# A change to a kernel

A Trainium2 kernel in raw Bass. Each change is traced through the code before it is run; then its result is given, and at the end why.

## The inputs

From the reference program:

~~~python
kernel_name = 'mk_seq_postln_d2_jaxref_r4_2c34e3'
~~~

The reference program's inputs, by name, type and shape:

~~~text
L0_attn_X: float32 [4, 1024, 256]
L0_attn_W_Q: float32 [8, 256, 32]
L0_attn_W_K: float32 [8, 256, 32]
L0_attn_W_V: float32 [8, 256, 32]
L0_attn_W_G: float32 [256, 256]
L0_attn_W_O: float32 [256, 256]
L0_attn_gn_weight: float32 [256]
L0_attn_gn_bias: float32 [256]
L0_ffn_w1_w: float32 [1024, 256]
L0_ffn_w1_s: float32 [1024]
L0_ffn_w2_w: float32 [1024, 256]
L0_ffn_w2_s: float32 [1024]
L0_ffn_h1_w: float32 [1024, 1024]
L0_ffn_h1_s: float32 [1024]
L0_ffn_h2_w: float32 [1024, 1024]
L0_ffn_h2_s: float32 [1024]
L0_ffn_w3_w: float32 [256, 1024]
L0_ffn_w3_s: float32 [256]
L1_attn_W_k: float32 [256, 256]
L1_attn_W_v: float32 [256, 256]
L1_attn_W_q: float32 [256, 256]
L1_ffn_W_r: float32 [256, 256]
L1_ffn_W_k: float32 [256, 256]
L1_ffn_W_v: float32 [256, 256]
L1_ffn_mu_r: float32 [256]
L1_ffn_mu_k: float32 [256]
~~~

## The kernel

This version passes the check below. Parts that the changes do not touch are left out, as marked.

~~~python
from contextlib import ExitStack
import concourse.bass as bass
from concourse import mybir
F32 = mybir.dt.float32
F32R = mybir.dt.float32r
I32 = mybir.dt.int32
ALU = mybir.AluOpType
ACT = mybir.ActivationFunctionType
AX_X = mybir.AxisListType.X
P = 128
BATCH, LENGTH, DIM = 4, 1024, 256
HEADS, HEAD = 8, 32
GROUPS, PER_GROUP = 2, 4
CHUNKS = LENGTH // P
KD = DIM // P
HID = 1024
KH = HID // P
NB, BS = 32, 8
HALF = NB // 2
TOK = BATCH * P
EPS = 1e-5
COL_W1, COL_W2 = 0, KD * HID
# ... lines 23 to 25 left out
FFN_COLS = COL_W3 + KH * DIM
RING = 4
LOOKS = 6
LOOK_STEP = 3752
LOOK_COLS = FFN_COLS - (LOOKS - 1) * LOOK_STEP
class Steps:
    def __init__(self, eng, sem, per_chunk):
        self.eng, self.sem, self.per_chunk = eng, sem, per_chunk
    def begin(self, c):
        self.c, self.k = c, 0
    def done(self, ins):
        ins.then_inc(self.sem, 1)
        self.k += 1
    def wait(self):
        self.eng.wait_ge(self.sem, self.c * self.per_chunk + self.k)
    def end(self):
        assert self.k == self.per_chunk, (self.k, self.per_chunk)
def build(nc, xT_d, x_d, rope_d, causal_d, ident_d, decay_d, wa_d, wo_d, gnw_d, gnb_d,
# ... lines 44 to 46 left out
    def sb(ctx, name, shape, dtype=F32):
        return ctx.enter_context(nc.sbuf_tensor(name, shape, dtype))
    def sem(ctx, name):
        return ctx.enter_context(nc.semaphore(name))
    with top:
        bank = [top.enter_context(nc.psum_tensor(f"bank{n}", [P, 512], F32)) for n in range(8)]
# ... lines 53 to 103 left out
        with ExitStack() as ctx:
# ... lines 105 to 169 left out
            N_GN = 7
            N_CONST = 7
# ... lines 172 to 185 left out
                def loads(c):
                    sp.wait_ge(proj_done, c * BATCH)
                    sp.dma_start(xT[:], xT_d[:, :, :, bass.ts(c, P)]).then_inc(xT_in, 16)
                    sp.wait_ge(rope_done, c * BATCH)
                    sp.dma_start(rope[:], rope_d[bass.ds(c, 1)].rearrange("o p a d -> (o p) a d")).then_inc(rope_in, 16)
                def loads_late(c):
                    sp.wait_ge(r1_done, c * 2)
                    sp.dma_start(xtok[:], x_rows(c)).then_inc(xtok_in, 16)
                    sp.wait_ge(ln1_done, c)
                    sp.dma_start(x1_rows(c - 1), r1[:]).then_inc(x1_out, 16)
                def x_rows(c):
                    return x_view[:, bass.ds(c, 1)].rearrange("p o b d -> p (o b) d")
                def x1_rows(c):
                    return x1_d[bass.ds(c, 1)].rearrange("o p b d -> (o p) b d")
# ... lines 200 to 205 left out
                def look_at(c):
                    if not isinstance(c, int):
                        sp.wait_ge(low_added, c - 1)
                    sp.dma_start(look[:], ffn_d[:, bass.ds((c - 1) * LOOK_STEP, LOOK_COLS)]).then_inc(look_in, 16)
# ... lines 210 to 226 left out
            def _(pe):
                pe.wait_ge(const_in, 16 * N_CONST)
                def project(c, b):
# ... lines 230 to 240 left out
                    ins.then_inc(proj_done, 1)
                def turn(c, b, first):
                    pe.wait_ge(rope_done, c * BATCH + b + 1)
                    if not first and b >= 2:
                        pe.wait_ge(r1_done, c * 2 + b - 3)
                    for t in range(4):
                        ins = nc.tensor.transpose(bank[4 + b][:, t * P:t * P + P],
                                                  qk[:, b, t * P:t * P + P], ident[:])
                    ins.then_inc(t_done, 1)
# ... lines 250 to 296 left out
                def body(c, last=False):
                    scores(c, 0)
                    if not last:
                        project(c + 1, 0)
                    outputs(c, 0)
                    outputs(c, 1)
                    scores(c, 1)
                    if not last:
                        project(c + 1, 1)
                    outputs(c, 2)
                    outputs(c, 3)
                    if not last:
                        project(c + 1, 2)
                        project(c + 1, 3)
                    out_product(c)
                    if not last:
                        for b in range(BATCH):
                            turn(c + 1, b, False)
# ... lines 315 to 324 left out
            def _(act):
                def value_gate(c, b, parity, first):
                    act.wait_ge(proj_done, c * BATCH + b + 1)
                    if not first:
                        act.wait_ge(y_done, (c - 1) * BATCH + b + 1)
                    nc.scalar.copy(v[:, b, :], bank[1][:, 0:DIM]).then_inc(v_done, 1)
                    nc.scalar.activation(gate[:, parity, b, :], bank[1][:, DIM:2 * DIM], ACT.Tanh,
                                         scale=0.5).then_inc(tanh_done, 1)
                def square(c, b):
                    act.wait_ge(centre_done, c * BATCH + b + 1)
                    nc.scalar.activation(ysq[:, b, :], y[:, b, :], ACT.Square).then_inc(ysq_done, 1)
                def z_transposed(c):
                    for k in range(KD):
                        act.wait_ge(zt_ps, c * 2 + k + 1)
                        nc.scalar.copy(zT[:, k, :], bank[4 + k][:]).then_inc(zT_done, 1)
                def turned_out(c):
                    for b in range(BATCH):
                        act.wait_ge(t_done, c * BATCH + b + 1)
                        nc.scalar.copy(qkT[:, b, :, :], bank[4 + b][:].rearrange("p (t n) -> p t n", t=4)
                                       ).then_inc(qkT_done, 1)
                def add_low_bits(c):
                    act.wait_ge(low_bits, c)
                    nc.scalar.activation(look[:], look[:].bitcast(I32), ACT.Copy,
                                         accum_out=low_sum[:, bass.ds(c, 1)]).then_inc(low_added, 1)
                def body(c, parity, last=False):
                    nxt = 1 - parity
                    if not last:
                        value_gate(c + 1, 0, nxt, False)
                    square(c, 0)
                    square(c, 1)
                    if not last:
                        value_gate(c + 1, 1, nxt, False)
                    square(c, 2)
                    square(c, 3)
                    if not last:
                        value_gate(c + 1, 2, nxt, False)
                        value_gate(c + 1, 3, nxt, False)
                    z_transposed(c)
                    if not last:
                        turned_out(c + 1)
                    if not (isinstance(c, int)):
                        add_low_bits(c)
# ... lines 367 to 378 left out
                def body(c):
                    pool.wait_ge(gn_ve, c + 1)
                    nc.gpsimd.tensor_tensor(rgn[:].rearrange("p b h -> p (b h)"), var[:].rearrange("p b h -> p (b h)"),
                                            inv_pow[:, 0:BATCH * HEADS], ALU.pow).then_inc(gn_rstd, 1)
                    pool.wait_ge(ve1, c + 1)
                    nc.gpsimd.tensor_tensor(rstd1[:], mv1[:, :, 1], inv_pow[:, 0:BATCH], ALU.pow).then_inc(rs1, 1)
# ... lines 385 to 390 left out
            def _(dve):
# ... lines 392 to 394 left out
                steps = Steps(dve, gn_steps, N_GN)
                def rotate(c, b, parity, first):
                    if b == 0:
                        dve.wait_ge(rope_in, (c + 1) * 16)
# ... lines 399 to 413 left out
                def masked(c, r):
                    dve.wait_ge(scores_done, c * 2 + r + 1)
                    for j in range(PER_GROUP):
                        nc.vector.tensor_tensor(
                            probs[:, j, :, :, :].rearrange("p b g n -> p (b g) n"),
                            bank[4 + j][:].rearrange("p (x n) -> p x n", n=P),
                            causal[:].unsqueeze(1).broadcast_to([P, 4, P]), ALU.mult).then_inc(probs_done, 1)
# ... lines 421 to 436 left out
                def variance(c):
                    dve.wait_ge(ysq_done, c * BATCH + BATCH)
                    vflat = var[:].rearrange("p b h -> p (b h)")
                    steps.done(nc.vector.tensor_reduce(vflat, ysq[:].rearrange("p b (h e) -> p (b h) e", e=HEAD),
                                                       AX_X, ALU.add))
                    steps.wait()
                    nc.vector.tensor_scalar(vflat, vflat, 1.0 / HEAD, EPS, ALU.mult, ALU.add).then_inc(gn_ve, 1)
                def gated(c, parity):
# ... lines 445 to 456 left out
                    nc.vector.scalar_tensor_tensor(out=y[:].rearrange("p b d -> p (b d)"),
                                                   in0=gate[:, parity, :, :].rearrange("p b d -> p (b d)"), scalar=0.5,
                                                   in1=y[:].rearrange("p b d -> p (b d)"), op0=ALU.mult,
                                                   op1=ALU.mult).then_inc(z_done, 1)
                def residual(c, first):
                    dve.wait_ge(xtok_in, (c + 1) * 16)
                    if not first:
# ... lines 464 to 471 left out
                    steps.end()
                def body(c, parity, first=False, last=False):
                    steps.begin(c)
                    masked(c, 0)
                    if not last:
                        rotate(c + 1, 0, 1 - parity, False)
                    collect(c, 0)
                    collect(c, 1)
                    masked(c, 1)
                    if not last:
                        rotate(c + 1, 1, 1 - parity, False)
                    collect(c, 2)
                    collect(c, 3)
                    variance(c)
                    if not last:
                        rotate(c + 1, 2, 1 - parity, False)
                    gated(c, parity)
                    if not last:
                        rotate(c + 1, 3, 1 - parity, False)
                    if not isinstance(c, int):
                        dve.wait_ge(look_in, c * 16)
                        w = look[:].bitcast(I32)
                        nc.vector.tensor_scalar(w, w, 0xFFF, None, ALU.bitwise_and).then_inc(low_bits, 1)
                    residual(c, first)
# ... lines 496 to 507 left out
        def shared(ctx):
            t = {}
            for name, shape in (
                    ("x1in", [P, BATCH, DIM]),
                    ("x1res", [P, BATCH, DIM]),
                    ("wide_a", [P, KD, TOK]),
                    ("wide_b", [P, KD, TOK]),
                    ("x2", [P, BATCH, DIM]),
                    ("x2res", [P, BATCH, DIM]),
                    ("kvq", [P, BATCH, 3 * DIM]),
                    ("S", [P, NB, BS, BS]),
                    ("tmp", [P, NB, BS, BS]),
                    ("norm", [P, BATCH, NB]),
                    ("root", [P, BATCH, NB]),
# ... lines 522 to 531 left out
            made.append(t)
            return t
        made = []
        with ExitStack() as ctx:
# ... lines 536 to 545 left out
        with ExitStack() as ctx:
            tw = shared(ctx)
            tw["a"] = sb(ctx, "hid_a", [P, KH, TOK])
            tw["b"] = sb(ctx, "hid_b", [P, KH, TOK])
            tw["ffn"] = sb(ctx, "ffn_w", [P, FFN_COLS])
        with ExitStack() as ctx:
            sem2 = lambda name: sem(ctx, name)
# ... lines 553 to 556 left out
            x1T_ps, x1T_done, x1lo_done = sem2("x1T_ps"), sem2("x1T_done"), sem2("x1lo_done")
            w12_ps, th_done, prod_mid, prod_done = sem2("w12_ps"), sem2("th_done"), sem2("prod_mid"), sem2("prod_done")
            hid_ps, act_done = sem2("hid_ps"), sem2("act_done")
            hi_done, lo_done = sem2("hi_done"), sem2("lo_done")
            w3_ps, scaled_done, r2_done = sem2("w3_ps"), sem2("scaled_done"), sem2("r2_done")
            ve2, rs2, ln2_steps, ln2_done = sem2("ve2"), sem2("rs2"), sem2("ln2_steps"), sem2("ln2_done")
            x2T_ps, x2T_done, kvq_ps, kvq_done = sem2("x2T_ps"), sem2("x2T_done"), sem2("kvq_ps"), sem2("kvq_done")
            ksq_done = sem2("ksq_done")
            scan_steps, tail_steps, x2_kept = sem2("scan_steps"), sem2("tail_steps"), sem2("x2_kept")
            pre_tanh, post_tanh = sem2("pre_tanh"), sem2("post_tanh")
            sq_done, sq_tanh = sem2("sq_done"), sem2("sq_tanh")
            ve3, rs3, ln3_steps, ln3_done = sem2("ve3"), sem2("rs3"), sem2("ln3_steps"), sem2("ln3_done")
            x3T_ps, x3T_col, x3T_done = sem2("x3T_ps"), sem2("x3T_col"), sem2("x3T_done")
            part_done, mixk_done, mixr_done = sem2("part_done"), sem2("mixk_done"), sem2("mixr_done")
            dk_ps, relu_done, kact_done = sem2("dk_ps"), sem2("relu_done"), sem2("kact_done")
            dr_ps, sig_done, dv_ps, gated4 = sem2("dr_ps"), sem2("sig_done"), sem2("dv_ps"), sem2("gated4")
            ve4, rs4, ln4_steps, ln4_done = sem2("ve4"), sem2("rs4"), sem2("ln4_steps"), sem2("ln4_done")
            N_FFN_IN = 11
            N_LN2, N_LN3, N_LN4 = 3, 6, 4
            N_NORM = 16
            N_SCAN = N_NORM + 2 * (BATCH - 1) + 2 * 4 * (BATCH - 1)
            N_TAIL = 2
            def pair(m):
                return (6, 4, 2, 0)[m % 4]
            SPLITS = 3 * KH
            def schedule(eng, body):
                for i in range(3):
                    body(i, True, i >= 1, i >= 2, i + 1 < CHUNKS)
                with eng.Fori(3, CHUNKS - 1) as i:
                    body(i, True, True, True, True)
                body(CHUNKS - 1, True, True, True, False)
                body(CHUNKS, False, True, True, False)
                body(CHUNKS + 1, False, False, True, False)
            def sync_program(sp, narrow_w):
                t = tn if narrow_w else tw
                def x1_rows(c):
                    return x1_d[bass.ds(c, 1)].rearrange("o p b d -> (o p) b d")
                def ring_load(c, n, free=None):
                    if free is not None:
                        sp.wait_ge(hid_ps, free)
                    sp.dma_start(t["ring"][:, n % RING].bitcast(F32).rearrange("p k n -> p (k n)"),
                                 ffn_s[:, COL_H1 + n * HID:COL_H1 + (n + 1) * HID]).then_inc(ring_in[n % RING], 16)
                out_view = out_d.rearrange("b (c p) d -> p c b d", p=P)
                sp.dma_start(t["x1in"][:], x1_rows(0)).then_inc(x1in_in, 16)
                sp.dma_start(t["x1res"][:], x1_rows(0)).then_inc(x1res_in, 16)
                if narrow_w:
                    for n in range(RING):
                        ring_load(0, n)
                else:
                    sp.dma_start(t["ffn"][:], ffn_d).then_inc(wide_in, 16)
                def body(i, ffn, scan, mix, more):
                    if more:
                        sp.wait_ge(x1T_ps, i * 2 + 2)
                        sp.dma_start(t["x1in"][:], x1_rows(i + 1)).then_inc(x1in_in, 16)
                    if scan and ffn:
                        sp.wait_ge(r2_done, i * 2)
                        sp.dma_start(t["x1res"][:], x1_rows(i)).then_inc(x1res_in, 16)
                    if ffn and narrow_w:
                        for n in range(RING, 2 * KH):
                            ring_load(i, n, i * 2 * KH + n - RING + 1)
                    if mix:
                        sp.wait_ge(ln4_done, i - 1)
                        sp.dma_start(out_view[:, bass.ds(i - 2, 1)].rearrange("p o b d -> p (o b) d"),
                                     t["y4"][:]).then_inc(out_done, 16)
                    if more and narrow_w:
                        for n in range(RING):
                            ring_load(i + 1, n, i * 2 * KH + 2 * KH - RING + n + 1)
                schedule(sp, body)
                sp.wait_ge(out_done, 16 * CHUNKS)
            def tensor_program(pe, narrow_w):
                t = tn if narrow_w else tw
                wide_a, wide_b, x2, x3 = t["wide_a"], t["wide_b"], t["x2"], t["x3"]
                pe.wait_ge(ffn_in, 16 * N_FFN_IN)
                if narrow_w:
                    pe.wait_ge(w123_in, 16 * 3)
                else:
                    pe.wait_ge(wide_in, 16)
                def weight(col, k, n, a, z):
                    return t["ffn"][:, col + k * n + a:col + k * n + z]
                def transposes(src, lo, ps):
                    for k in range(KD):
                        for b in range(BATCH):
                            ins = nc.tensor.transpose(bank[lo + k][:, b * P:b * P + P], src[:, b, k * P:k * P + P],
                                                      ident[:])
                        ins.then_inc(ps, 1)
                def x1_transposed(c):
                    pe.wait_ge(x1in_in, (c + 1) * 16)
                    transposes(t["x1in"], 6, x1T_ps)
                def product(out, pairs, first=True, last=True):
                    for n, (a, b) in enumerate(pairs):
                        ins = nc.tensor.matmul(out, a, b, start=(first and n == 0), stop=(last and n == len(pairs) - 1))
                    return ins
                def up(c, tiles, first=False):
                    if tiles[0] == 0:
                        pe.wait_ge(x1T_done, c * 2 + 2)
                        if narrow_w:
                            pe.wait_ge(x1lo_done, c * 2 + 2)
                    for m in tiles:
                        if m >= 4:
                            pe.wait_ge(prod_done, c * KH + m - 3)
                        elif m == 1 and not (isinstance(c, int) and c < 3):
                            pe.wait_ge(gated4, (c - 2) * 2)
                        elif m == 3 and not first:
                            pe.wait_ge(scaled_done, c * 2)
                        cols = slice(m * P, m * P + P)
                        for n in range(2):
                            if narrow_w:
                                w = (w1r, w2r)[n]
                                pairs = [(w[:, k, cols], x[:, k, :]) for k in range(KD) for x in (t["x1hi"], t["x1lo"])]
                            else:
                                pairs = [(weight((COL_W1, COL_W2)[n], k, HID, m * P, m * P + P), wide_a[:, k, :])
                                         for k in range(KD)]
                            ins = product(bank[pair(m) + n][:], pairs)
                        ins.then_inc(w12_ps, 1)
                def hidden(c, layer, m):
                    n = layer * KH + m
                    if not narrow_w:
                        if m == 0 and layer == 0:
                            pe.wait_ge(prod_done, c * KH + KH)
                        if m == 0 and layer == 1:
                            pe.wait_ge(act_done, c * 2 * KH + KH)
                        if n >= 4:
                            pe.wait_ge(act_done, c * 2 * KH + n - 3)
                        src = t["ab"[layer]]
                        ins = product(bank[m % 4][:],
                                      [(weight(COL_H1, n * KH + k, P, 0, P), src[:, k, :]) for k in range(KH)])
                        ins.then_inc(hid_ps, 1)
                        return
                    pe.wait_ge(ring_in[n % RING], c * (2 * KH // RING) * 16 + (n // RING + 1) * 16)
                    if n >= 4:
                        pe.wait_ge(hi_done, c * SPLITS + KH + n - 3)
                    else:
                        pe.wait_ge(prod_done, c * KH + KH)
                    hi, lo = (t["a_hi"], t["a_lo"]) if layer == 0 else (t["b_hi"], t["b_lo"])
                    w = t["ring"][:, n % RING]
                    if m == 0:
                        for k in range(KH):
                            pe.wait_ge(hi_done, c * SPLITS + layer * KH + k + 1)
                            product(bank[0][:], [(w[:, k, :], hi[:, k, :])], first=(k == 0), last=False)
                        pe.wait_ge(lo_done, c * SPLITS + layer * KH + KH)
                        ins = product(bank[0][:], [(w[:, k, :], lo[:, k, :]) for k in range(KH)], first=False)
                    else:
                        ins = product(bank[m % 4][:], [(w[:, k, :], x[:, k, :]) for k in range(KH) for x in (hi, lo)])
                    ins.then_inc(hid_ps, 1)
                def down(c):
                    if narrow_w:
                        pe.wait_ge(hi_done, c * SPLITS + 3 * KH)
                        pe.wait_ge(lo_done, c * SPLITS + 3 * KH)
                    else:
                        pe.wait_ge(act_done, c * 2 * KH + 2 * KH)
                    for b in range(BATCH):
                        rows = slice(b * P, b * P + P)
                        if narrow_w:
                            pairs = [(x[:, k, rows], w3r[:, k, :]) for k in range(KH) for x in (t["a_hi"], t["a_lo"])]
                        else:
                            pairs = [(t["a"][:, k, rows], weight(COL_W3, k, DIM, 0, DIM)) for k in range(KH)]
                        ins = product(bank[b // 2][:, (b % 2) * DIM:(b % 2) * DIM + DIM], pairs)
                        if b % 2:
                            ins.then_inc(w3_ps, 1)
                def scan_inputs(c):
                    pe.wait_ge(x2T_done, c * 2 + 2)
                    for b in range(BATCH):
                        lo = 4 if b % 2 == 0 else 6
                        if b >= 2:
                            pe.wait_ge(kvq_done, c * 2 * BATCH + 2 * (b - 1))
                        for n, (a, z) in enumerate(((0, 512), (512, 768))):
                            ins = product(bank[lo + n][:, 0:z - a],
                                          [(wide_b[:, k, b * P:b * P + P], wkvq[:, k, a:z]) for k in range(KD)])
                        ins.then_inc(kvq_ps, 1)
                def by_row(src, w, lo, ps):
                    for b in range(BATCH):
                        ins = product(bank[lo + b // 2][:, (b % 2) * DIM:(b % 2) * DIM + DIM],
                                      [(src[:, k, b * P:b * P + P], w[:, k, :]) for k in range(KD)])
                        if b % 2:
                            ins.then_inc(ps, 1)
                def mix_in(c):
                    pe.wait_ge(mixk_done, c * 2 + 2)
                    for m in range(KD):
                        product(bank[4 + m][:], [(wk[:, k, m * P:m * P + P], wide_a[:, k, :]) for k in range(KD)]
                                ).then_inc(dk_ps, 1)
                    pe.wait_ge(mixr_done, c * 2 + 2)
                    by_row(wide_b, wr, 6, dr_ps)
                def body(i, ffn, scan, mix, more):
                    c, d = i - 1, i - 2
                    if ffn:
                        up(i, range(2, KH), first=not scan)
                    if scan:
                        pe.wait_ge(ln2_done, c + 1)
                        if ffn:
                            pe.wait_ge(prod_done, i * KH + 6)
                        transposes(x2, 6, x2T_ps)
                        scan_inputs(c)
                    if mix:
                        pe.wait_ge(ln3_done, d + 1)
                        if scan:
                            pe.wait_ge(kvq_done, c * 2 * BATCH + 6)
                        transposes(x3, 4, x3T_ps)
                    if ffn:
                        for m in range(KH):
                            hidden(i, 0, m)
                    if mix:
                        mix_in(d)
                    if ffn:
                        hidden(i, 1, 0)
                    if mix:
                        pe.wait_ge(kact_done, d * 2 + 2)
                        by_row(wide_a, wv, 4, dv_ps)
                    if ffn:
                        hidden(i, 1, 1)
                        if more:
                            if mix:
                                pe.wait_ge(sig_done, d * 2 + 2)
                            elif scan:
                                pe.wait_ge(kvq_done, i * 2 * BATCH)
                            x1_transposed(i + 1)
                        for m in range(2, KH):
                            hidden(i, 1, m)
                        if more:
                            up(i + 1, range(2))
                        down(i)
                x1_transposed(0)
                up(0, range(2))
                schedule(pe, body)
            def scalar_program(act, narrow_w):
                t = tn if narrow_w else tw
                wide_a, wide_b, S, tmp, kvq, x2 = t["wide_a"], t["wide_b"], t["S"], t["tmp"], t["kvq"], t["x2"]
                x3T, y4 = t["x3T"], t["y4"]
                act.wait_ge(ffn_in, 16 * N_FFN_IN)
                act.wait_ge(prep, 9)
                def evacuate(dst, lo, c, ps, done):
                    for k in range(KD):
                        act.wait_ge(ps, c * 2 + k + 1)
                        nc.scalar.copy(dst[:, k, :], bank[lo + k][:]).then_inc(done, 1)
                def scan_tanh(c, n, hf):
                    act.wait_ge(pre_tanh, c * 8 + 2 * n + hf + 1)
                    half = S[:, hf * HALF:hf * HALF + HALF, :, :].rearrange("p n i j -> p (n i j)")
                    nc.scalar.activation(half, half, ACT.Tanh).then_inc(post_tanh, 1)
                def product_hi(c, m):
                    act.wait_ge(prod_done, c * KH + m + 1)
                    nc.scalar.copy(t["a_hi"][:, m, :], t["whole"][:, m % 4, :]).then_inc(hi_done, 1)
                def gelu(c, layer, m):
                    n = layer * KH + m
                    act.wait_ge(hid_ps, c * 2 * KH + n + 1)
                    scale = (hs1, hs2)[layer][:, m:m + 1]
                    if not narrow_w:
                        nc.scalar.activation(t["ba"[layer]][:, m, :], bank[m % 4][:], ACT.Gelu,
                                             scale=scale).then_inc(act_done, 1)
                        return
                    act.wait_ge(lo_done, c * SPLITS + KH + n - 3)
                    nc.scalar.activation(t["whole"][:, m % 4, :], bank[m % 4][:], ACT.Gelu, scale=scale).then_inc(act_done, 1)
                    nc.scalar.activation((t["b_hi"], t["a_hi"])[layer][:, m, :], bank[m % 4][:], ACT.Gelu,
                                         scale=scale).then_inc(hi_done, 1)
                def body(i, ffn, scan, mix, more):
                    c, d = i - 1, i - 2
                    started = isinstance(i, int) and i == 0
                    if ffn:
                        for m in range(KH):
                            if not narrow_w:
                                if m == 0 and not started:
                                    act.wait_ge(w3_ps, i * 2)
                                dst = t["a"][:, m, :]
                            else:
                                if m >= 4 or not started:
                                    act.wait_ge(lo_done, i * SPLITS + m - 3)
                                dst = t["whole"][:, m % 4, :]
                            act.wait_ge(w12_ps, i * KH + m + 1)
                            nc.scalar.activation(dst, bank[pair(m)][:], ACT.Tanh, scale=s1half[:, m:m + 1]
                                                 ).then_inc(th_done, 1)
                            if narrow_w and m >= 1:
                                product_hi(i, m - 1)
                        if narrow_w:
                            product_hi(i, KH - 1)
                    if scan:
                        evacuate(wide_b, 6, c, x2T_ps, x2T_done)
                    def silu_tanh():
                        act.wait_ge(sq_done, (d + 1) * 2 * BATCH)
                        nc.scalar.activation(tmp[:, 0:HALF, :, :].rearrange("p n i j -> p (n i j)"),
                                             t["Sq"][:].rearrange("p b d -> p (b d)"), ACT.Tanh,
                                             scale=0.5).then_inc(sq_tanh, 1)
                    def kvq_out(b):
                        lo = 4 if b % 2 == 0 else 6
                        act.wait_ge(kvq_ps, c * BATCH + b + 1)
                        if mix:
                            act.wait_ge(sq_done, (c - 1) * 2 * BATCH + 2 * b + 2)
                        nc.scalar.copy(kvq[:, b, 0:512], bank[lo][:]).then_inc(kvq_done, 1)
                        nc.scalar.copy(kvq[:, b, 512:768], bank[lo + 1][:, 0:DIM]).then_inc(kvq_done, 1)
                    def part(dst, nu):
                        for k in range(KD):
                            nc.scalar.activation(dst[:, k, :].rearrange("p (b n) -> p b n", b=BATCH),
                                                 x3T[:, k, :, 0:P], ACT.Copy, scale=nu[:, k:k + 1]).then_inc(part_done, 1)
                    if scan:
                        kvq_out(0)
                    if mix:
                        silu_tanh()
                    if scan:
                        for b in range(1, BATCH):
                            kvq_out(b)
                        act.wait_ge(kvq_done, (c + 1) * 2 * BATCH)
                        if mix:
                            act.wait_ge(ln3_steps, (c - 1) * N_LN3 + 3)
                        nc.scalar.activation(tmp[:, 0:HALF, :, :].rearrange("p n i j -> p (n i j)").rearrange(
                            "p (b d) -> p b d", b=BATCH), kvq[:, :, 0:DIM], ACT.Square).then_inc(ksq_done, 1)
                    if mix:
                        nc.scalar.copy(x3T[:, :, :, 0], x3T[:, :, :, P]).then_inc(x3T_col, 1)
                        act.wait_ge(x3T_col, d + 1)
                        for k in range(KD):
                            act.wait_ge(x3T_ps, d * 2 + k + 1)
                            nc.scalar.copy(x3T[:, k, :, 1:P + 1], bank[4 + k][:].rearrange("p (b n) -> p b n", b=BATCH)
                                           ).then_inc(x3T_done, 1)
                        act.wait_ge(x3T_done, d * 2 + 2)
                        if not (isinstance(i, int) and i == 2):
                            act.wait_ge(dv_ps, d * 2)
                        part(wide_a, nu_k)
                        part(wide_b, nu_r)
                    if scan:
                        nc.scalar.copy(t["x2res"][:], x2[:]).then_inc(x2_kept, 1)
                    for n in range(2 * KH):
                        if ffn:
                            gelu(i, n // KH, n % KH)
                        if scan:
                            if n == 2:
                                scan_tanh(c, 0, 0)
                                scan_tanh(c, 0, 1)
                            if n in (5, 7, 9, 12, 14):
                                half = (5, 7, 0, 9, 12, 14).index(n)
                                scan_tanh(c, 1 + half // 2, half % 2)
                        if n == KH - 1:
                            if mix:
                                act.wait_ge(dk_ps, d * 2 + 2)
                                for k in range(KD):
                                    nc.scalar.activation(wide_a[:, k, :], bank[4 + k][:], ACT.Relu).then_inc(relu_done, 1)
                                act.wait_ge(relu_done, d * 2 + 2)
                                for k in range(KD):
                                    nc.scalar.activation(wide_a[:, k, :], wide_a[:, k, :], ACT.Square).then_inc(kact_done, 1)
                                if not (isinstance(i, int) and i == 2):
                                    act.wait_ge(out_done, (i - 2) * 16)
                                for r in range(2):
                                    act.wait_ge(dr_ps, d * 2 + r + 1)
# ... lines 895 to 897 left out
                            if scan:
                                scan_tanh(c, 2, 0)
                        if more and n == KH + 1:
                            evacuate(t["x1hi"] if narrow_w else wide_a, 6, i + 1, x1T_ps, x1T_done)
                evacuate(t["x1hi"] if narrow_w else wide_a, 6, 0, x1T_ps, x1T_done)
                schedule(act, body)
            def gpsimd_program(pool, narrow_w):
                t = tn if narrow_w else tw
                def root(dst, src, n, expo, ready, done, c):
                    pool.wait_ge(ready, c + 1)
                    nc.gpsimd.tensor_tensor(dst, src, expo[:, 0:n], ALU.pow).then_inc(done, 1)
                def low_part(layer, m, c):
                    hi, lo = (t["b_hi"], t["b_lo"]) if layer == 1 else (t["a_hi"], t["a_lo"])
                    pool.wait_ge(hi_done, c * SPLITS + layer * KH + m + 1)
                    nc.gpsimd.tensor_tensor(lo[:, m, :], t["whole"][:, m % 4, :], hi[:, m, :].bitcast(F32),
                                            ALU.subtract).then_inc(lo_done, 1)
                def body(i, ffn, scan, mix, more):
                    if scan:
                        root(t["rstd2"][:], t["mv2"][:, :, 1], BATCH, inv_pow, ve2, rs2, i - 1)
                    if ffn and narrow_w:
                        for m in range(KH):
                            low_part(0, m, i)
                    if mix:
                        root(t["rstd3"][:], t["mv3"][:, :, 1], BATCH, inv_pow, ve3, rs3, i - 2)
                    for n in range(2 * KH):
                        if ffn and narrow_w:
                            low_part(1 + n // KH, n % KH, i)
                        if mix and n == KH + 1:
                            root(t["rstd4"][:], t["mv4"][:, :, 1], BATCH, inv_pow, ve4, rs4, i - 2)
                schedule(pool, body)
            def vector_program(dve, narrow_w):
                t = tn if narrow_w else tw
                wide_a, wide_b, S, tmp, kvq = t["wide_a"], t["wide_b"], t["S"], t["tmp"], t["kvq"]
                x3T, y4, x2, x3, Sq, delta = t["x3T"], t["y4"], t["x2"], t["x3"], t["Sq"], t["delta"]
                dve.wait_ge(ffn_in, 16 * N_FFN_IN)
                nc.vector.tensor_scalar(s1half[:], s1[:], 0.5, None, ALU.mult).then_inc(prep, 1)
# ... lines 934 to 941 left out
                dve.wait_ge(prep, 9)
                ln2, ln3, ln4 = (Steps(dve, ln2_steps, N_LN2), Steps(dve, ln3_steps, N_LN3),
                                 Steps(dve, ln4_steps, N_LN4))
                scan, tail = Steps(dve, scan_steps, N_SCAN), Steps(dve, tail_steps, N_TAIL)
                kb4 = kvq[:, :, 0:DIM].rearrange("p b (n j) -> p b n j", j=BS)
                def x1_low(c):
                    for k in range(KD):
                        dve.wait_ge(x1T_done, c * 2 + k + 1)
                        nc.vector.tensor_tensor(t["x1lo"][:, k, :], bank[6 + k][:], t["x1hi"][:, k, :].bitcast(F32),
                                                ALU.subtract).then_inc(x1lo_done, 1)
                def product(c, m):
                    w = t["whole"][:, m % 4, :] if narrow_w else t["a"][:, m, :]
                    dve.wait_ge(th_done, c * KH + m + 1)
                    nc.vector.scalar_tensor_tensor(out=w, in0=w, scalar=1.0, in1=bank[pair(m)][:], op0=ALU.add,
                                                   op1=ALU.mult).then_inc(prod_mid, 1)
                    dve.wait_ge(prod_mid, c * KH + m + 1)
                    nc.vector.scalar_tensor_tensor(out=w, in0=bank[pair(m) + 1][:],
                                                   scalar=s12half[:, m:m + 1], in1=w,
                                                   op0=ALU.mult, op1=ALU.mult).then_inc(prod_done, 1)
                def key_norms(c):
                    scan.begin(c)
                    x, y, z = (t[n][:].rearrange("p b n -> p (b n)") for n in ("norm", "root", "newton"))
                    dve.wait_ge(ksq_done, c + 1)
                    scan.done(nc.vector.tensor_reduce(x, tmp[:, 0:HALF, :, :].rearrange("p n i j -> p (n i) j"),
                                                      AX_X, ALU.add))
# ... lines 967 to 994 left out
                def parts(s, hf):
                    n0 = hf * HALF
                    k, v, q = (kvq[:, s, a * DIM + n0 * BS:a * DIM + (n0 + HALF) * BS].rearrange(
                        "p (n j) -> p n j", j=BS) for a in range(3))
                    return k, v, q, S[:, n0:n0 + HALF], tmp[:, n0:n0 + HALF]
                def along_j(x):
                    return x.unsqueeze(2).broadcast_to([P, HALF, BS, BS])
                def along_i(x):
                    return x.unsqueeze(3).broadcast_to([P, HALF, BS, BS])
                def first_update(c):
                    for hf in range(2):
                        k, v, q, s, _ = parts(0, hf)
                        nc.vector.tensor_tensor(s, along_i(v), along_j(k), ALU.mult).then_inc(pre_tanh, 1)
                def read_out(c, s, hf, steps):
                    k, v, q, st, w = parts(s, hf)
                    dve.wait_ge(post_tanh, c * 8 + 2 * s + hf + 1)
                    steps.done(nc.vector.tensor_tensor(w, st, along_j(q), ALU.mult))
                    steps.wait()
                    nc.vector.tensor_reduce(Sq[:, s, hf * HALF * BS:(hf + 1) * HALF * BS].rearrange(
                        "p (n i) -> p n i", i=BS), w, AX_X, ALU.add).then_inc(sq_done, 1)
# ... lines 1015 to 1027 left out
                def scan_step(c, s):
                    for hf in range(2):
                        read_out(c, s, hf, scan)
                        update(c, s + 1, hf)
                def scan_out(c):
                    tail.begin(c)
                    for hf in range(2):
                        read_out(c, BATCH - 1, hf, tail)
                    tail.end()
                    ln3.begin(c)
                    dve.wait_ge(sq_tanh, c + 1)
                    dve.wait_ge(x2_kept, c + 1)
                    sqf = Sq[:].rearrange("p b d -> p (b d)")
                    thf = tmp[:, 0:HALF, :, :].rearrange("p n i j -> p (n i j)")
                    x3f = x3[:].rearrange("p b d -> p (b d)")
                    ln3.done(nc.vector.scalar_tensor_tensor(out=x3f, in0=thf, scalar=1.0, in1=sqf,
                                                            op0=ALU.add, op1=ALU.mult))
                    ln3.wait()
                    ln3.done(nc.vector.scalar_tensor_tensor(out=x3f, in0=x3f, scalar=0.5, in1=sqf,
                                                            op0=ALU.mult, op1=ALU.mult))
                    ln3.wait()
                    ln3.done(nc.vector.tensor_tensor(x3[:], x3[:], t["x2res"][:], ALU.add))
                    layernorm(dve, ln3, x3, t["mv3"], t["rstd3"], ve3, rs3, c, ln3_done)
                    ln3.end()
                def mix_inputs(d, n, dst, mu, done):
                    for k in range(KD):
                        dve.wait_ge(part_done, d * 4 + 2 * n + k + 1)
                        w = dst[:, k, :].rearrange("p (b n) -> p b n", b=BATCH)
                        nc.vector.scalar_tensor_tensor(out=w, in0=x3T[:, k, :, 1:P + 1], scalar=mu[:, k:k + 1],
                                                       in1=w, op0=ALU.mult, op1=ALU.add).then_inc(done, 1)
# ... lines 1058 to 1072 left out
                def ffn_out(c):
                    ln2.begin(c)
                    dve.wait_ge(x1res_in, (c + 1) * 16)
                    for n in range(2):
                        dve.wait_ge(w3_ps, c * 2 + n + 1)
                        nc.vector.tensor_tensor(x2[:, 2 * n:2 * n + 2, :],
                                                bank[n][:].rearrange("p (b d) -> p b d", b=2),
                                                s3[:].unsqueeze(1).broadcast_to([P, 2, DIM]),
                                                ALU.mult).then_inc(scaled_done, 1)
                    for n in range(2):
                        dve.wait_ge(scaled_done, c * 2 + n + 1)
                        w = x2[:, 2 * n:2 * n + 2, :]
                        nc.vector.tensor_tensor(w, w, t["x1res"][:, 2 * n:2 * n + 2, :], ALU.add).then_inc(r2_done, 1)
                    dve.wait_ge(r2_done, c * 2 + 2)
                    layernorm(dve, ln2, x2, t["mv2"], t["rstd2"], ve2, rs2, c, ln2_done)
                    ln2.end()
                def body(i, ffn, has_scan, mix, more):
                    c, d = i - 1, i - 2
                    if has_scan:
                        ffn_out(c)
                    if ffn:
                        for m in range(KH):
                            product(i, m)
                    if mix:
                        scan_out(d)
                    if has_scan:
                        key_norms(c)
                        first_update(c)
                    if mix:
                        mix_inputs(d, 0, wide_a, mu_k, mixk_done)
                        mix_inputs(d, 1, wide_b, mu_r, mixr_done)
                    if has_scan:
                        scan_step(c, 0)
                        scan_step(c, 1)
                    if mix:
                        mix_result(d)
                    if more and narrow_w:
                        x1_low(i + 1)
                    if has_scan:
                        scan_step(c, 2)
                        scan.end()
                if narrow_w:
                    x1_low(0)
                schedule(dve, body)
            block = ctx.enter_context(nc.Block())
            @block.sync
            def _(sp):
                flag = sp.value_load(wide_flag[0:1, 0:1], min_val=0, max_val=1)
                with sp.If(flag > 0):
                    sync_program(sp, False)
                with sp.Else():
                    sync_program(sp, True)
            @block.tensor
            def _(pe):
                flag = pe.value_load(wide_flag[0:1, 0:1], min_val=0, max_val=1)
                with pe.If(flag > 0):
                    tensor_program(pe, False)
                with pe.Else():
                    tensor_program(pe, True)
            @block.scalar
            def _(act):
                flag = act.value_load(wide_flag[0:1, 0:1], min_val=0, max_val=1)
                with act.If(flag > 0):
                    scalar_program(act, False)
                with act.Else():
                    scalar_program(act, True)
            @block.gpsimd
            def _(pool):
                flag = pool.value_load(wide_flag[0:1, 0:1], min_val=0, max_val=1)
                with pool.If(flag > 0):
                    gpsimd_program(pool, False)
                with pool.Else():
                    gpsimd_program(pool, True)
            @block.vector
            def _(dve):
                flag = dve.value_load(wide_flag[0:1, 0:1], min_val=0, max_val=1)
                with dve.If(flag > 0):
                    vector_program(dve, False)
                with dve.Else():
                    vector_program(dve, True)
def tables():
# ... lines 1154 to 1160 left out
    sign = np.tile([-1.0, 1.0], half)
# ... lines 1162 to 1164 left out
    for n, (s, power) in enumerate(((scale, local), (1.0 / scale, -local))):
        decay = gammas[None, :] ** power[:, None]
        for m, trig in enumerate((np.cos(angle), np.sin(angle))):
            row = np.repeat(trig * s, 2, axis=1) * (sign if m else 1.0)
            rope[:, m, n] = decay[:, :, None] * row[:, None, :]
    rope = rope.reshape(CHUNKS, P, 2, 2 * DIM)
    causal = np.triu(np.ones((P, P)))
    across = np.zeros((P, GROUPS, P))
    for g in range(GROUPS):
        for j in range(PER_GROUP):
            r = slice(j * HEAD, (j + 1) * HEAD)
            across[r, g, r] = gammas[g * PER_GROUP + j] ** P
    return {n: np.ascontiguousarray(a, dtype=np.float32) for n, a in
            dict(rope=rope, causal=causal, ident=np.eye(P), decay=across).items()}
def kernel(**inputs):
# ... lines 1180 to 1183 left out
    def tiles(w):
        return w.reshape(-1, P, w.shape[1]).transpose(1, 0, 2)
    def columns(w):
        return w.reshape(-1, P).T
    def by_output_tile(w):
        return w.reshape(KH, P, KH, P).transpose(1, 2, 0, 3).reshape(P, -1)
    X = a["L0_attn_X"]
# ... lines 1191 to 1198 left out
        ffn=np.concatenate([
            tiles(a["L0_ffn_w1_w"].T).reshape(P, -1), tiles(a["L0_ffn_w2_w"].T).reshape(P, -1),
            by_output_tile(a["L0_ffn_h1_w"].T), by_output_tile(a["L0_ffn_h2_w"].T),
            tiles(a["L0_ffn_w3_w"].T).reshape(P, -1)], axis=1),
# ... lines 1203 to 1210 left out
    t = {n: nc.dram_tensor(f"{n}_dram", x.shape, mybir.dt.from_np(x.dtype), kind="ExternalInput").ap()
         for n, x in arrays.items()}
    t_out = nc.dram_tensor("out_dram", (BATCH, LENGTH, DIM), F32, kind="ExternalOutput").ap()
    t_x1 = nc.dram_tensor("x1_dram", (CHUNKS, P, BATCH, DIM), F32, kind="Internal").ap()
    t_ffn = nc.dram_tensor("ffn_copy_dram", (P, FFN_COLS), F32, kind="Internal").ap()
# ... lines 1216 to 1222 left out
~~~

## The check

Each version is built for the chip and then run in the instruction-level simulator with its race detector on. The run must end, and the outputs must be finite and agree with the reference within bounds. A version can fail by a data race, a semaphore race, a deadlock, NaN or inf, wrong values, a read of memory that it has not written, or a refusal by the build. The simulator fills memory that was never written with NaN and refuses most reads of bytes that still belong to an earlier tile. The race detector takes semaphore waits and drains, with what follows from them, as order. Queue order serves between TensorE's matmuls and transposes, except in the row-tile case below; on another engine it does not order a compute instruction's write after an earlier compute instruction's read, whatever the distance. It also counts as data races, when nothing orders them, two engines on one PSUM bank and 32-partition quadrant, reads included; two matmuls from different row tiles of one tiling mode into one bank and quadrant; and two Pool instructions in which different Q7 cores both read or both write the same 16 partitions, the cores being counted from each operand's start partition. A wait on an engine's compute instruction covers its earlier compute instructions. Most reads of SBUF or PSUM bytes last written under another tensor's name are refused, padding included.

## Change 1, to the kernel above

~~~diff
--- before.py
+++ after.py
@@ -577,7 +577,7 @@
             N_SCAN = N_NORM + 2 * (BATCH - 1) + 2 * 4 * (BATCH - 1)
             N_TAIL = 2
             def pair(m):
-                return (6, 4, 2, 0)[m % 4]
+                return (6, 4, 2, 6, 4, 0, 2, 0)[m]
             SPLITS = 3 * KH
             def schedule(eng, body):
                 for i in range(3):
@@ -652,11 +652,12 @@
                         if narrow_w:
                             pe.wait_ge(x1lo_done, c * 2 + 2)
                     for m in tiles:
-                        if m >= 4:
-                            pe.wait_ge(prod_done, c * KH + m - 3)
+                        before = {3: 0, 4: 1, 6: 2, 7: 5}
+                        if m in before:
+                            pe.wait_ge(prod_done, c * KH + before[m] + 1)
                         elif m == 1 and not (isinstance(c, int) and c < 3):
                             pe.wait_ge(gated4, (c - 2) * 2)
-                        elif m == 3 and not first:
+                        elif m == 5 and not first:
                             pe.wait_ge(scaled_done, c * 2)
                         cols = slice(m * P, m * P + P)
                         for n in range(2):
@@ -739,20 +740,27 @@
                 def body(i, ffn, scan, mix, more):
                     c, d = i - 1, i - 2
                     if ffn:
-                        up(i, range(2, KH), first=not scan)
+                        up(i, range(3, KH - 1), first=not scan)
                     if scan:
                         pe.wait_ge(ln2_done, c + 1)
                         if ffn:
-                            pe.wait_ge(prod_done, i * KH + 6)
+                            pe.wait_ge(prod_done, i * KH + 4)
                         transposes(x2, 6, x2T_ps)
+                    if ffn:
+                        up(i, [KH - 1])
+                    if scan:
+                        if ffn:
+                            pe.wait_ge(prod_done, i * KH + 5)
                         scan_inputs(c)
+                    if ffn:
+                        hidden(i, 0, 0)
                     if mix:
                         pe.wait_ge(ln3_done, d + 1)
                         if scan:
                             pe.wait_ge(kvq_done, c * 2 * BATCH + 6)
                         transposes(x3, 4, x3T_ps)
                     if ffn:
-                        for m in range(KH):
+                        for m in range(1, KH):
                             hidden(i, 0, m)
                     if mix:
                         mix_in(d)
@@ -772,10 +780,10 @@
                         for m in range(2, KH):
                             hidden(i, 1, m)
                         if more:
-                            up(i + 1, range(2))
+                            up(i + 1, range(3))
                         down(i)
                 x1_transposed(0)
-                up(0, range(2))
+                up(0, range(3))
                 schedule(pe, body)
             def scalar_program(act, narrow_w):
                 t = tn if narrow_w else tw
@@ -822,11 +830,18 @@
                             act.wait_ge(w12_ps, i * KH + m + 1)
                             nc.scalar.activation(dst, bank[pair(m)][:], ACT.Tanh, scale=s1half[:, m:m + 1]
                                                  ).then_inc(th_done, 1)
-                            if narrow_w and m >= 1:
+                            if narrow_w and m == 2:
+                                if not started:
+                                    act.wait_ge(w3_ps, i * 2)
+                                product_hi(i, 0)
+                                product_hi(i, 1)
+                            if narrow_w and m >= 3:
                                 product_hi(i, m - 1)
+                            if scan and m == KH - 2:
+                                evacuate(wide_b, 6, c, x2T_ps, x2T_done)
                         if narrow_w:
                             product_hi(i, KH - 1)
-                    if scan:
+                    elif scan:
                         evacuate(wide_b, 6, c, x2T_ps, x2T_done)
                     def silu_tanh():
                         act.wait_ge(sq_done, (d + 1) * 2 * BATCH)
@@ -844,19 +859,7 @@
                         for k in range(KD):
                             nc.scalar.activation(dst[:, k, :].rearrange("p (b n) -> p b n", b=BATCH),
                                                  x3T[:, k, :, 0:P], ACT.Copy, scale=nu[:, k:k + 1]).then_inc(part_done, 1)
-                    if scan:
-                        kvq_out(0)
-                    if mix:
-                        silu_tanh()
-                    if scan:
-                        for b in range(1, BATCH):
-                            kvq_out(b)
-                        act.wait_ge(kvq_done, (c + 1) * 2 * BATCH)
-                        if mix:
-                            act.wait_ge(ln3_steps, (c - 1) * N_LN3 + 3)
-                        nc.scalar.activation(tmp[:, 0:HALF, :, :].rearrange("p n i j -> p (n i j)").rearrange(
-                            "p (b d) -> p b d", b=BATCH), kvq[:, :, 0:DIM], ACT.Square).then_inc(ksq_done, 1)
-                    if mix:
+                    def mix_parts():
                         nc.scalar.copy(x3T[:, :, :, 0], x3T[:, :, :, P]).then_inc(x3T_col, 1)
                         act.wait_ge(x3T_col, d + 1)
                         for k in range(KD):
@@ -869,10 +872,26 @@
                         part(wide_a, nu_k)
                         part(wide_b, nu_r)
                     if scan:
-                        nc.scalar.copy(t["x2res"][:], x2[:]).then_inc(x2_kept, 1)
+                        kvq_out(0)
+                        kvq_out(1)
+                    if mix:
+                        silu_tanh()
+                    if scan:
+                        kvq_out(2)
+                        kvq_out(3)
+                        act.wait_ge(kvq_done, (c + 1) * 2 * BATCH)
+                        if mix:
+                            act.wait_ge(ln3_steps, (c - 1) * N_LN3 + 3)
+                        nc.scalar.activation(tmp[:, 0:HALF, :, :].rearrange("p n i j -> p (n i j)").rearrange(
+                            "p (b d) -> p b d", b=BATCH), kvq[:, :, 0:DIM], ACT.Square).then_inc(ksq_done, 1)
                     for n in range(2 * KH):
                         if ffn:
                             gelu(i, n // KH, n % KH)
+                        if n == 0:
+                            if mix:
+                                mix_parts()
+                            if scan:
+                                nc.scalar.copy(t["x2res"][:], x2[:]).then_inc(x2_kept, 1)
                         if scan:
                             if n == 2:
                                 scan_tanh(c, 0, 0)
@@ -1091,7 +1110,7 @@
                     if has_scan:
                         ffn_out(c)
                     if ffn:
-                        for m in range(KH):
+                        for m in range(3, KH):
                             product(i, m)
                     if mix:
                         scan_out(d)
@@ -1111,8 +1130,13 @@
                     if has_scan:
                         scan_step(c, 2)
                         scan.end()
+                    if more:
+                        for m in range(3):
+                            product(i + 1, m)
                 if narrow_w:
                     x1_low(0)
+                for m in range(3):
+                    product(0, m)
                 schedule(dve, body)
             block = ctx.enter_context(nc.Block())
             @block.sync
~~~

### Trace

1. The hunks in order.
 - `pair`: bank pairs for m=0..7 become 6,4,2,6,4,0,2,0 (each is that bank and the next).
 - `up`: the `prod_done` waits are keyed by `before`; the `scaled_done` wait moves from m=3 to m=5.
 - PE `body`: `up` runs 3..6, then x2 transposes (banks 6,7), then tile 7, `scan_inputs` (banks 4 to 7), `hidden(i,0,0)` (bank 0), x3 transposes (4,5), and the rest of layer 0. `up(i + 1, range(3))` runs before `down(i)`; the prologue also takes three tiles.
 - ACT: `product_hi` starts at m=2 behind a `w3_ps` wait; `evacuate` into `wide_b` comes at m=6.
 - ACT: `mix_parts` and the `x2res` copy move behind gelu 0; `kvq_out(1)` precedes `silu_tanh`.
 - DVE: products 0..2 of chunk i+1 move to the end of body i; body i keeps 3..7.

2. Does each tile of `up` inside one chunk wait for the former user of its pair? Tile 3 (6,7) follows tile 0 and waits `c*KH + 1`. Tile 4 (4,5) follows tile 1 and waits `c*KH + 2`. Tile 6 (2,3) follows tile 2 and waits `c*KH + 3`. Tile 7 (0,1) follows tile 5 and waits `c*KH + 6`. Products finish in the order m=0..7 and both stages read the banks before `prod_done`, so these four are covered. Tile 5 follows `down(c-1)` in banks 0,1; `scaled_done` at c*2 covers DVE's reads, and `first` skips it only for chunk 0.

3. Is the x2 path ordered on banks 6,7 and 4,5? The transposes wait `prod_done` i*8+4, which is tile 3, the last user of 6,7. `scan_inputs` waits i*8+5, which is tile 4, the last user of 4,5, and `x2T_done`, which frees 6,7. ACT's evacuation after tanh 6 needs tile 6, issued before the transposes. The transposes and that evacuation do not wait on tile 7, and tile 7 is issued before `scan_inputs`, so no cycle appears.

4. Can the new DVE and ACT order deadlock at the start? DVE runs `product(0,0..2)` before the schedule. ACT issues tanh 0,1,2 from `w12_ps` 1..3, which `up(0, range(3))` supplies. At m=2 `product_hi` 0 and 1 need `prod_done` 1 and 2. Tanh 4 waits `lo_done` 1, which Pool's `low_part(0,0,0)` gives after `hi_done` 1. For i=1, `act.wait_ge(w3_ps, 2)` needs `down(0)`, which waits only on chunk 0's splits. The start-up closes.

5. Does moving `mix_parts` behind gelu 0 block? Gelu 0 needs `hid_ps`, from `hidden(i,0,0)`, now before the x3 transposes. That matmul group needs all eight `hi_done` and `lo_done` of layer 0; ACT's `product_hi` gives the `hi_done`, and Pool issues the `lo_done` ones before `root` for `rstd3`. DVE's `scan_out(d)` follows its products. In the wide path `mix_parts` overwrites `wide_a` after gelu 0, hence after `up(i, [7])` has read it. `x2_kept` is needed only by the next body's `scan_out`. No cycle is visible, although `mix_result` and `key_norms` are partly unseen.

6. The remaining boundary is tile 2 of the next chunk. It now issues in `up(i + 1, range(3))`, before `down(i)`, and writes banks 2 and 3. Who used them last? `hidden(i, 1, m)` writes `bank[m % 4]`: m=6 (n=14) fills bank 2 and m=7 (n=15) fills bank 3. Their readers are ACT's gelu 14 and 15, two activations each in the narrow path. Is there a wait for those reads before tile 2?

7. The waits on PE, taken for i=0, narrow path:
 - `hidden(0,1,7)`: `hi_done` ≥ 8+15-3 = 20. `product_hi` gives 8 and gelu n brings 8+n+1, so 20 is gelu 11. The `ring_in` wait concerns weights only.
 - `up(1, ...)` with `tiles[0] == 0`: `x1T_done` ≥ 4, incremented by ACT's `evacuate` at `n == KH + 1`, i.e. after gelu 9; and `x1lo_done` ≥ 4, which DVE raises after `x1T_done`.
 - m=1: c=1 is an int below 3, so `gated4` is skipped.
 - m=2: not in `before`, not 1, not 5, so no wait at all.
 The furthest gelu known finished is 11. Gelu 14 and 15 are not covered.

8. Could a completed `down` cover it? `down(0)` waits `hi_done` 24 and `lo_done` 24, which would cover gelu 15, but it follows `up(1, range(3))` on the queue. Formerly tile 2 was issued in the next body, after `down`, so that wait stood before it; the move removed the cover. TensorE's own order cannot hold an ACT read.

9. The wide path: `hidden` at n=15 waits `act_done` ≥ 12, gelu 0..11, and `x1T_done` again follows gelu 9. The same gap is there, so the flag's value does not matter.

10. A middle trip, i=4: `up(5, ...)` adds `gated4` ≥ 6, raised in DVE's `mix_result(2)`. That body is left out, but trip 0 already runs without it and exposes the pair, as do trips 1 and others with `more`.

11. How close are the accesses? PE finishes n=15 into bank 3, then streams tiles 0 and 1, then tile 2 into bank 2 and bank 3, while ACT may still be reading n=14 or n=15. The Trainium skill's PSUM page says a TensorE write and a ScalarE read on one bank and quadrant must be kept apart by a semaphore, since the hardware neither arbitrates nor stalls. Even if ACT usually wins by time, no semaphore says so; and if ACT loses, tile 2's first matmul overwrites the hidden values.

12. Tiles 0 and 1 at that point: bank 6 was evacuated (`x1T_done`, `x1lo_done`), and banks 4,5 were last product tile 4 at i=0, covered by layer 0's `prod_done` wait. These are as safe as printed lines show.

13. Weighing: the reordered start, x2 path and gelu 0 path hold on the printed lines. The unguarded write of banks 2,3 by tile 2 against gelu 14 and 15 is present from the first body, on both flag paths. Wrong values could follow from it, but the detector meets the unordered pair first. The forecast is a data race on PSUM banks 2 and 3.

Verdict before the run: it fails with a data race (chance of passing: 4 in 100).

### Result

The version failed with a data race.

~~~text
PsumBankConflict: PSUM bank conflict (core 0): PE WRITE(bank2) and the earlier Activation READ(bank2) both use PSUM bank 2, partitions 0-31, and nothing orders them: the earlier instruction is Activation instruction #200 and engine PE is only synchronized with Activation instructions through #194.
Prior Instruction I-7106 : ACT Activation out=[dt.float32r@a_hi_set+3072:[[4096, 128], [1, 512]]] in=[dt.float32@bank2_set:[[512, 128], [1, 512]], 0, dt.float32@hs2_set+6:[[8, 128], [1, 1]], 0] func=ActivationFunctionType.Gelu  update:S[hi_done]++1
Current Instruction I-3994 :  PE Matmult out=[dt.float32@bank2_set:[[512, 128], [1, 512]]] in=[dt.float32r@x1hi_set:[[1024, 128], [1, 512]], dt.float32r@w1r_set+256:[[2048, 128], [1, 128]]] start_tensor_calc=True stop_tensor_calc=False tile_size=(128, 128) tile_position=(0, 0) 
~~~

## Trying a fix

Steps 6 to 9 found this fault. PE's current write to bank2 with `w1r` columns from 256 is tile 2; Activation #200, reading bank2 with `hs2` column 6, is gelu 14 into `a_hi`. PE is synchronized only through #194. Tile 2 needs a wait through gelu 15, on either flag path.

~~~diff
--- before.py
+++ after.py
@@ -658,4 +658,9 @@
                         elif m == 1 and not (isinstance(c, int) and c < 3):
                             pe.wait_ge(gated4, (c - 2) * 2)
+                        elif m == 2 and not (isinstance(c, int) and c == 0):
+                            if narrow_w:
+                                pe.wait_ge(hi_done, c * SPLITS)
+                            else:
+                                pe.wait_ge(act_done, c * 2 * KH)
                         elif m == 5 and not first:
                             pe.wait_ge(scaled_done, c * 2)
~~~

For chunk c the wait counts all 24 `hi_done` or 16 `act_done` increments of each earlier chunk, so gelu 14 and 15 have read banks 2 and 3. Both gelus depend on `hid_ps` already issued, and their scan work precedes DVE's next-chunk products, so no cycle appears. `down(i)` already needs the same counts. The main risk is a second fault in the moved mix or scan parts, some lines of which are unprinted. Chance of passing: 86 in 100.

The patched version passed the check.

The run confirms that the `m == 2` wait leaves no conflict that the check reports. The patched version was not run on a chip. The patch cures the fault. It gives up the overlap of tile 2 with gelu 14 and 15, and tile 2's bank 2 half also waits for gelu 15, which only bank 3 needs. Tiles 0 and 1 still go ahead. No printed result shows that a run took the wide branch, so its wait rests on the count above.

## Why change 1 failed

The rule is the checker's bank and quadrant rule, which the Trainium skill's PSUM page also states. Before the change, tile 2 ran in the next body, after `down`, whose wait `c * SPLITS + 3 * KH` (or `c * 2 * KH + 2 * KH` when wide) covered gelu 15.

Results on a chip could be wrong: that page reports a collision error and wrong reads, and an early matmul would overwrite unread hidden values.

The trace in hindsight. The forecast was right. Steps 6 to 8 decided it: tile 2 had no wait, and `down`'s wait came too late on the queue. The failing run bears out step 7's count.

Step 10 places the increment of `gated4` in `mix_result`, whose body is left out; the finding did not need it. Step 5's "No cycle is visible" leaned partly on unseen lines; the patched version keeps that order and only adds the tile 2 wait, and the check found no deadlock there. The message shows bank 2 in the narrow path; it does not show bank 3 or the wide path, though the patched version guards both.

To carry over. When a matmul tile is moved earlier on TensorE past another group, list the waits that group made, and check that one of them was not the only cover for another engine's last accesses to the PSUM banks the tile overwrites.
